# A change to a kernel

A Trainium2 kernel in raw Bass. Each change is traced through the code before it is run; then its result is given, and at the end why.

## The inputs

From the reference program:

~~~python
kernel_name = 'mk_xattn_ffn_d1_seqx_r4_236a9b'
_drawn_inputs = setup_inputs
def setup_inputs(seed: int=0):
    np.random.seed(seed)
    _w = jnp.asarray
    def _rec_inputs():
        import jax
        import jax.numpy as jnp
        _rk = jax.random.key(seed)
        x = -0.0002928 + 1 * jax.random.normal(jax.random.fold_in(_rk, 1), (2, 1024, 256), jnp.float32)
        _lenS = 1024 - jax.random.randint(jax.random.fold_in(_rk, 7), (2,), 0, max(1, 1024 // 4) + 1, jnp.int32)
        _lenS2 = 154 - jax.random.randint(jax.random.fold_in(_rk, 8), (2,), 0, max(1, 154 // 4) + 1, jnp.int32)
        _ctx_1024P = jax.random.normal(jax.random.fold_in(_rk, 11), (2, 16, 256), jnp.float32)
        _ctx_1024c = jax.random.dirichlet(jax.random.fold_in(_rk, 511), 0.3 * jnp.ones((16,), jnp.float32), (2, 154))
        _ctx_1024t = jnp.einsum('bsk,bkd->bsd', _ctx_1024c, _ctx_1024P)
        _ctx_1024t = _ctx_1024t * jax.lax.rsqrt(jnp.mean(jnp.square(_ctx_1024t)) + 1e-12) * 0.953939
        ctx_1024 = 0.000227908 + 0.99994 * (_ctx_1024t + 0.3 * jax.random.normal(jax.random.fold_in(_rk, 611), (2, 154, 256), jnp.float32))
        return (x, ctx_1024)
    x, ctx_1024 = _rec_inputs()
    def _L0_xattn_setup():
        import jax, jax.numpy as jnp
        import numpy as np
        HEADS = 16
        key = jax.random.key(seed)
        ks = jax.random.split(key, 6)
        b, n, m, dim = (2, 512, 128, 256)
        s = dim ** (-0.5)
        return {'x': jax.random.normal(ks[0], (b, n, dim), jnp.float32), 'mem': jax.random.normal(ks[1], (b, m, dim), jnp.float32), 'Wq': jax.random.normal(ks[2], (dim, dim), jnp.float32) * s, 'Wkv': jax.random.normal(ks[3], (dim, 2 * dim), jnp.float32) * s, 'Wout': jax.random.normal(ks[4], (dim, dim), jnp.float32) * s, 'bout': jnp.zeros((dim,), jnp.float32)}
    _L0_xattn_all = _L0_xattn_setup()
    _L0_xattn_in = {k: v for k, v in _L0_xattn_all.items() if k in ('Wq', 'Wkv', 'Wout', 'bout')}
    del _L0_xattn_all
    def _L0_ffn_setup():
        import jax, jax.numpy as jnp
        import numpy as np
        key = jax.random.key(seed)
        k0, k1, k2, k3 = jax.random.split(key, 4)
        B, S, D, F, E = (8, 512, 256, 512, 8)
        x = jax.random.normal(k0, (B, S, D), dtype=jnp.float32)
        Wg = jax.random.normal(k1, (D, E), dtype=jnp.float32) * 0.02
        W1 = jax.random.normal(k2, (E, D, F), dtype=jnp.float32) * 0.02
        W2 = jax.random.normal(k3, (E, F, D), dtype=jnp.float32) * 0.02
        return {'x': x, 'Wg': Wg, 'W1': W1, 'W2': W2}
    _L0_ffn_all = _L0_ffn_setup()
    _L0_ffn_in = {k: v for k, v in _L0_ffn_all.items() if k in ('Wg', 'W1', 'W2')}
    del _L0_ffn_all
    return {'x': x, 'ctx_1024': ctx_1024, 'L0_xattn_Wq': _L0_xattn_in['Wq'], 'L0_xattn_Wkv': _L0_xattn_in['Wkv'], 'L0_xattn_Wout': _L0_xattn_in['Wout'], 'L0_xattn_bout': _L0_xattn_in['bout'], 'L0_ffn_Wg': _L0_ffn_in['Wg'], 'L0_ffn_W1': _L0_ffn_in['W1'], 'L0_ffn_W2': _L0_ffn_in['W2']}
def setup_inputs(seed=0):
    import zlib
    import numpy as np
    out = dict(_drawn_inputs(seed))
    spreads = {'L0_xattn_bout': (0.0, 0.1)}
    factors = {'L0_ffn_Wg': 4.095, 'L0_ffn_W1': 3.907, 'L0_ffn_W2': 3.83}
    for name, (base, spread) in spreads.items():
        noise = np.random.default_rng([zlib.crc32(name.encode()), seed]).standard_normal(out[name].shape)
        drawn = base * np.exp(spread * noise) if base else spread * noise
        out[name] = jnp.asarray(drawn.astype(out[name].dtype))
    for name, factor in factors.items():
        out[name] = (out[name] * factor).astype(out[name].dtype)
    return out
~~~

## The kernel

This version passes the check below. Parts that the changes do not touch are left out, as marked.

~~~python
from contextlib import ExitStack
import concourse.bass as bass
from concourse import mybir
F32 = mybir.dt.float32
BF16 = mybir.dt.bfloat16
I32 = mybir.dt.int32
U32 = mybir.dt.uint32
U16 = mybir.dt.uint16
ALU = mybir.AluOpType
ACT = mybir.ActivationFunctionType
AX = mybir.AxisListType
P = 128
NB = 2
S = 1024
M = 154
D = 256
KT = D // P
H = 16
HD = D // H
NG = 4
GH = H // NG
J = M + S
JT = -(-J // P)
JP = JT * P
QT = S // P
T = NB * S
TT = T // P
E = 8
F = 512
FT = F // P
CAP = T // E
NS = (T + E * (P - 1)) // P + 1
SCALE = float(HD) ** -0.5
# ... lines 34 to 41 left out
RING = 4
NST = 3
NS = -(-NS // RING) * RING
NS_MOST = (T // P + E // 2) // RING * RING
NOWHERE = 1 << 20
KROWS = NPROD * HD
SROWS = KROWS + 2
VC = 32
# ... lines 50 to 55 left out
STEPS = []
# ... lines 57 to 63 left out
NSTEP = len(STEPS)
# ... lines 65 to 79 left out
        c0 = c
    return out
def halves(pieces):
    cut = min(range(1, len(pieces)), key=lambda i: abs(sum(p[2] - p[1] for p in pieces[:i]) - sum(p[2] - p[1] for p in pieces[i:])))
# ... lines 84 to 87 left out
def xattn_ffn(nc, x, ctx, Wq, Wkv, Wout, bout, Wg, W1, W2, out, rows_d, qd, kd, sums_d, recs_d, force_shift=False):
    es = ExitStack()
    with es:
        def sb(name, shape, dt=F32):
            return es.enter_context(nc.sbuf_tensor(name, shape, dt))
        def sem(name):
            return es.enter_context(nc.semaphore(name))
# ... lines 95 to 102 left out
        piece_f = sb("piece_f", [P, 2304])
# ... lines 104 to 106 left out
        c0 = GH * QT * 3
# ... lines 108 to 118 left out
        c0 = NB * KT * JP
        bias = mid[:, c0:c0 + D]
# ... lines 121 to 127 left out
        flat = flat_t[:, :]
# ... lines 129 to 133 left out
        c0 = WK0 + NB * 2 * D
# ... lines 135 to 141 left out
        ident = sb("ident", [P, P])
        ident_b = sb("ident_b", [P, P], BF16)
        tri = sb("tri", [P, P], BF16)
        heads = sb("heads", [P, P])
        same_e = sb("same_e", [P, P], BF16)
        prev_e = sb("prev_e", [P, P], BF16)
        before = sb("before", [P, P], BF16)
        ones_b = sb("ones_b", [P, P], BF16)
# ... lines 150 to 152 left out
        fcol = sb("fcol", [P, P])
        frow = sb("frow", [P, 4])
# ... lines 155 to 166 left out
        zeros_b = sb("zeros_b", [P, P], BF16)
        ps = es.enter_context(nc.psum_tensor("ps", [P, 4096], F32))
        def bank(i):
            return ps[:, 512 * i:512 * i + 512]
# ... lines 171 to 188 left out
        iota_made = sem("iota_made")
# ... lines 190 to 192 left out
        dve_step = sem("dve_step")
# ... lines 194 to 242 left out
        lg_ready = sem("lg_ready")
        lsub_done = sem("lsub_done")
# ... lines 245 to 256 stand in the diff
        idx_done = sem("idx_done")
# ... lines 258 to 285 left out
        VJ = [n for n, j in enumerate(JOBS) if j[0] == "v"]
# ... lines 287 to 295 left out
        def work(n):
            a = mid[:, work_at[0]:work_at[0] + n]
# ... lines 298 to 306 stand in the diff
        xs_sb = [work(XW) for _ in range(RING)]
# ... lines 308 to 311 left out
        NXT = 3
        HC = GH * HD
        on_sb = piece_f[:, 0:2 * 5 * HC].rearrange("p (a c) -> p a c", a=2)
        c0 = 2 * 5 * HC
        xt2_sb = piece_f[:, c0:c0 + NXT * 2 * D].rearrange("p (a n) -> p a n", a=NXT)
# ... lines 317 to 378 stand in the diff
            xr = x.rearrange("b (t p) d -> p (b t) d", p=P)
# ... lines 380 to 387 left out
            sp.dma_start(bias[:, :], bout.partition_broadcast(P)).then_inc(bias_in, 16)
# ... lines 389 to 434 left out
            def pack(g):
                b, k, pa = g // NG, g % NG // 2, g % 2
                for r in range(GH):
                    at = GH * HD * pa + HD * r
# ... lines 439 to 442 left out
            def spread(g):
# ... lines 444 to 449 left out
                for r in range(GH):
                    at = GH * HD * pa + HD * r
# ... lines 452 to 487 left out
            with sp.If(fl > 0):
                for u in range(RING):
                    sp.wait_ge(sent[u], 16 * (NS // RING))
        @blk.gpsimd
        def _(pool):
            nc.gpsimd.memset(ones_b[:, :], 1.0).then_inc(ones_made, 1)
            nc.gpsimd.memset(zeros_b[:, :], 0.0).then_inc(ones_made, 1)
            nc.gpsimd.memset(ident[:, :], 0.0).then_inc(ident_made, 1)
            pool.wait_ge(ident_made, 1)
            nc.gpsimd.affine_select(out=ident[:, :], in_=ident[:, :], compare_op=ALU.not_equal, fill=1.0,
                                    base=0, pattern=[[-1, P]], channel_multiplier=1).then_inc(ident_made, 1)
# ... lines 499 to 506 stand in the diff
                nc.gpsimd.memset(k_st[i][0:KROWS, :, J:JP].bitcast(F32), 0.0).then_inc(st_made, 1)
                made += 2
            pool.wait_ge(st_made, made)
            for i in range(2):
                nc.gpsimd.memset(v_st[i][:, 0:JT - 1, :, HD:HD + 1], 1.0).then_inc(st_made, 1)
                made += 1
            pool.wait_ge(st_made, made)
            for i in range(2):
                nc.gpsimd.memset(v_st[i][0:J - (JT - 1) * P, JT - 1, :, HD:HD + 1], 1.0).then_inc(st_made, 1)
# ... lines 516 to 519 left out
            nc.gpsimd.affine_select(out=tri[:, :], in_=tri[:, :], compare_op=ALU.is_ge, fill=NEG,
                                    base=0, pattern=[[-1, P]], channel_multiplier=1).then_inc(tri_made, 1)
# ... lines 522 to 540 left out
            for t in range(TT):
                nc.gpsimd.tensor_tensor(xres[:, t, :], xres[:, t, :], bias, ALU.add).then_inc(biased, 1)
            pool.wait_ge(vcopy_done, len(VJ))
            def scale(g):
                b, k, at = g // NG, g % NG // 2, GH * HD * (g % 2)
# ... lines 546 to 548 left out
                nc.gpsimd.tensor_tensor(pk[at:at + GH * HD, b, k, :], pk[at:at + GH * HD, b, k, :], den[at:at + GH * HD, :],
                                        ALU.mult).then_inc(scaled, 1)
                pool.wait_ge(scaled, g + 1)
            for g in range(2 * NG - 1):
                if g + 2 < 2 * NG:
# ... lines 554 to 560 stand in the diff
                nc.gpsimd.tensor_tensor(take_ix[u][:, :], slot_tok[:, bass.ds(k, 1)], zero1[:, :], ALU.add).then_inc(took, 1)
                pool.wait_ge(took, at)
                pool.sem_inc(index_there, 1)
                pool.indirect_dma_start(xs_sb[u], None, rows_d[:, :], bass.IndirectOffsetOnAxis(take_ix[u][:, :], 0),
                                        bounds_check=T - 1, oob_is_err=False).then_inc(xs_in[u], 16)
            out_rows = out.rearrange("b s d -> (b s) d")
            def give(u, k, at):
                pool.wait_ge(fy_done, k + 1 + 2)
                nc.gpsimd.tensor_tensor(give_ix[u][:, :], slot_tok[:, bass.ds(k, 1)], zero1[:, :], ALU.add).then_inc(took, 1)
                pool.wait_ge(took, at)
# ... lines 571 to 585 left out
            at = 2 * NS_MOST - RING
# ... lines 587 to 599 left out
        def _(act):
# ... lines 601 to 648 left out
            def exps(g0):
                for s in range(NSTEP):
                    c0 = STEPS[s][0][2]
                    c1 = STEPS[s][-1][2] + S - STEPS[s][-1][1]
                    for r in range(GH):
# ... lines 654 to 656 left out
                        nc.scalar.activation(pbuf[:, s % 2, r, c0:c1], st_ps[(s * GH + r) % NST][:, c0:c1], ACT.Exp,
                                             scale=SCALE).then_inc(exp_done, 1)
# ... lines 659 to 676 left out
            def normal(t):
                nc.scalar.activation((xn2a if t < QT else xn2b)[:, t % QT, :], xres[:, t, :], ACT.Identity,
                                     bias=shift2[:, t:t + 1], scale=rstd[:, t:t + 1]).then_inc(xn2s_done, 1)
# ... lines 680 to 700 left out
            root2(1, QT, QT)
# ... lines 702 to 706 left out
            nc.scalar.activation(warm[:, 2:3], ones_b[0:1, 0:1], ACT.Exp)
            act.wait_ge(lsub_done, 1)
# ... lines 709 to 715 stand in the diff
                e = act.value_load(r_texp[0:1, bass.ds(k, 1)], min_val=0, max_val=E - 1)
                act.wait_ge(fh_ready, k + 1)
                nc.scalar.copy(w1c_sb[pa], w1_sb[:, bass.ds(e * (KT * F), KT * F)]).then_inc(fw_done, 1)
            def ffn_x(pa, k):
                act.wait_ge(fx_ready, k + 1)
                act.wait_ge(fh_ready, k + 1)
                nc.scalar.copy(xT_sb[pa], bank(pa)[:, 0:D]).then_inc(fx_done, 1)
            def ffn_h(pa, k):
                act.wait_ge(fh_ready, k + 1 + 2)
                act.wait_ge(fy_ready, k + 1)
                nc.scalar.activation(hT_sb[pa], bank(2 + pa), ACT.Gelu).then_inc(fg_done, 1)
            def tiles(k, last):
                for u in range(RING):
                    nxt = u < RING - 1 or not last
# ... lines 730 to 746 left out
        def _(pe):
# ... lines 748 to 884 left out
            def wout(n):
                t, b = WTILES[n], WTILES[n] // QT
                for i in range(2):
                    at = (t % QT + i) * P
# ... lines 889 to 914 left out
            def flip(n, half):
                pe.wait_ge(last_raw, n + 1)
                for i in range(4):
                    at = (4 * half + i) * P
# ... lines 919 to 965 left out
            def keep_running(n):
                for _ in range(n):
                    nc.tensor.matmul(bank(4)[:, 0:P], ones_b[:, :], same_e[:, :], start=True, stop=True)
# ... lines 969 to 989 stand in the diff
                pe.wait_ge(fx_done, k + 1)
                for kk in range(KT):
                    last = nc.tensor.transpose(bank(pa)[:, kk * P:(kk + 1) * P], xs_sb[u][:, kk * P:(kk + 1) * P], ident[:, :])
                last.then_inc(fx_ready, 1)
            def ffn_w1(pa, k):
# ... lines 995 to 997 left out
                for c in range(FT):
                    for kk in range(KT):
                        last = nc.tensor.matmul(bank(2 + pa)[:, c * P:(c + 1) * P],
# ... lines 1001 to 1003 left out
            def ffn_w2(pa, k):
# ... lines 1005 to 1007 left out
                for kk in range(FT):
# ... lines 1009 to 1015 stand in the diff
                ffn_xt(0, k, nth)
# ... lines 1017 to 1035 left out
        def _(v):
            steps = [0]
            def seq(ins):
                steps[0] += 1
                ins.then_inc(dve_step, 1)
                v.wait_ge(dve_step, steps[0])
# ... lines 1042 to 1093 left out
            def indices(op, val):
                if op is None:
                    seq(nc.vector.tensor_copy(fcol[:, :], icol))
                    seq(nc.vector.tensor_copy(frow[:, 0:1], irow[:, :]))
                else:
                    seq(nc.vector.tensor_scalar(ic2, icol, val, None, op))
                    seq(nc.vector.tensor_scalar(ir2[:, :], irow[:, :], val, None, op))
# ... lines 1101 to 1127 stand in the diff
                    o = b * PER_B + m * PER_HALF
                    for c, (a, z) in enumerate([(o, o + 2), (o + 2, o + PER_HALF)]):
                        nc.vector.reduce_max(bpeak[:, b, m, c:c + 1], n2[:, a:z], AX.X).then_inc(bound_done, 1)
            def set_flag(b):
# ... lines 1132 to 1135 left out
                seq(nc.vector.tensor_tensor(bsum, bsum, job_bank(jn)[0:1, KT * P:2 * KT * P], ALU.mult))
                seq(nc.vector.reduce_max(bnd[0:1, 0:1], bsum, AX.X))
                nc.vector.tensor_scalar(flag[0:1, b:b + 1], bnd[0:1, 0:1], limit, None, ALU.is_gt).then_inc(flag_done, 1)
# ... lines 1139 to 1176 left out
            def take_maxima(pa, g0):
# ... lines 1178 to 1191 left out
                nc.vector.tensor_tensor(shift[:, :, :, 1].rearrange("p q h -> p h q"), mrow[:, :, :], hi,
                                        ALU.subtract).then_inc(sh_done[pa], 1)
# ... lines 1194 to 1199 left out
                nc.vector.reciprocal(recs_t[:, :], sums_t[:, :]).then_inc(recs_done, 1)
            def masks(g0):
# ... lines 1202 to 1207 stand in the diff
                        v.wait_ge(exp_done, (g0 * NSTEP + s) * GH + r + 1 + NST)
                        for (t, q0, c0) in STEPS[s]:
# ... lines 1210 to 1213 left out
                            a = pbuf[:, s % 2, r, c0:c0 + w]
                            last = nc.vector.scalar_tensor_tensor(a, a, 3.0e38, seen[:, off:off + w], ALU.min, ALU.mult)
# ... lines 1216 to 1280 left out
            means2(0, QT)
            x1_pair(4)
            x1_pair(5)
            refine2(0, 0, QT, True)
# ... lines 1285 to 1287 left out
                stats2(n)
# ... lines 1289 to 1410 stand in the diff
                if left is not None:
                    v.wait_ge(sent[u], left)
                nc.vector.scalar_tensor_tensor(y_sb[u], bank(6 + u % 2)[:, 0:D], slot_gate[:, bass.ds(k, 1)], xs_sb[u][:, D:XW],
                                               ALU.mult, ALU.add).then_inc(fy_done, 1)
# ... lines 1415 to 1433 left out
def kernel(**inputs):
# ... lines 1435 to 1439 left out
    for name in _INS:
        a = _np.ascontiguousarray(inputs[name])
        arrays[f"in_{name}"] = a
        args.append(nc.dram_tensor(f"in_{name}", a.shape, mybir.dt.from_np(a.dtype), kind="ExternalInput").ap())
    for i, (shape, dtype) in enumerate(_OUTS):
        args.append(nc.dram_tensor(f"out_{i}", shape, mybir.dt.from_np(_np.dtype(dtype)), kind="ExternalOutput").ap())
    for name, shape, dtype in _SCRATCH:
        args.append(nc.dram_tensor(name, shape, dtype, kind="Internal").ap())
# ... lines 1448 to 1450 left out
~~~

## The check

Each version is built for the chip and then run in the instruction-level simulator with its race detector on. The run must end, and the outputs must be finite and agree with the reference within bounds. A version can fail by a data race, a semaphore race, a deadlock, NaN or inf, wrong values, a read of memory that it has not written, or a refusal by the build. The simulator fills memory that was never written with NaN and refuses most reads of bytes that still belong to an earlier tile.

## Change 1, to the kernel above

~~~diff
--- before.py
+++ after.py
@@ -245,12 +245,23 @@
         lexp_done = sem("lexp_done")
         probs_done = sem("probs_done")
         pt_ready = sem("pt_ready")
+        cand_made = sem("cand_made")
         cnt_done = sem("cnt_done")
+        acnt_done = sem("acnt_done")
         tot_ready = sem("tot_ready")
         sel_done = sem("sel_done")
         selT_ready = sem("selT_ready")
-        hot_done = sem("hot_done")
+        ind_done = sem("ind_done")
+        tot_there = sem("tot_there")
+        tot_done = sem("tot_done")
+        n_ready = sem("n_ready")
+        size_done = sem("size_done")
         rank_ready = sem("rank_ready")
+        of_tile_done = sem("of_tile_done")
+        tile_v_done = sem("tile_v_done")
+        row_v_done = sem("row_v_done")
+        gate_v_done = sem("gate_v_done")
+        gates_ready = sem("gates_ready")
         texp_done = sem("texp_done")
         tile_made = sem("tile_made")
         slots_ready = sem("slots_ready")
@@ -298,9 +309,11 @@
             work_at[0] += n
             assert work_at[0] <= NB * NG * S
             return a
-        of_tile = work(TT * NS).rearrange("p (t n) -> p t n", t=TT)
-        hv = work(TT * 2 * NS).rearrange("p (t c n) -> p t c n", t=TT, c=2)
-        in_tile = [work(P) for _ in range(RING)]
+        of_tile = work(TT * NS // 2).bitcast(BF16).rearrange("p (t n) -> p t n", t=TT)
+        tile_v = work(TT * NS // 2).bitcast(BF16).rearrange("p (t n) -> p t n", t=TT)
+        row_v = work(TT * NS // 2).bitcast(BF16).rearrange("p (t n) -> p t n", t=TT)
+        gate_v = work(TT * 3 * NS // 2).bitcast(BF16).rearrange("p (t c n) -> p t c n", t=TT, c=3)
+        in_tile = [work(P // 2).bitcast(BF16) for _ in range(TT)]
         xT_sb = [work(D) for _ in range(2)]
         hT_sb = [work(F) for _ in range(2)]
         y_sb = [work(D) for _ in range(RING)]
@@ -317,62 +330,81 @@
         w1c_sb = [piece_f[:, i * KT * F:(i + 1) * KT * F] for i in range(2)]
         TE = TT * E
         route = [[v_st[i][:, :, :, :].rearrange("p t h c -> p (t h c)"), 0] for i in range(2)]
+        route.append([flat[:, 2 * QT * D:2 * QT * D + JT * GH * VC], 0])
         def rwork(i, n):
             buf, at = route[i]
             route[i][1] += n
             assert route[i][1] <= JT * GH * VC
             return buf[:, at:at + n]
         r_probs = rwork(0, TE)
-        r_max = rwork(0, TT)
-        r_PT = rwork(0, P)
-        r_junk = rwork(0, P)
-        r_eq = rwork(0, P)
-        r_sel = rwork(0, P)
+        r_keep = rwork(0, TE)
         r_one = rwork(0, P)
-        r_tmp = rwork(0, TE)
-        r_hot = rwork(0, TE)
-        r_te = rwork(1, TE)
-        r_inc = rwork(1, TE)
-        r_reset = rwork(1, TE)
+        r_int = rwork(0, P).bitcast(I32)
+        r_low = rwork(0, P)
+        r_key = [rwork(0, P) for _ in range(2)]
+        r_scan = rwork(0, P)
+        r_side = rwork(0, P)
+        r_order = rwork(0, P)
+        r_junk = [rwork(1, P // 2).bitcast(BF16) for _ in range(3)]
+        r_eq = rwork(2, P)
+        r_sel = rwork(1, P // 2).bitcast(BF16)
+        r_held = rwork(2, TE)
+        r_peak = rwork(2, TE)
+        r_hot = rwork(2, TE)
+        r_tmp = rwork(2, TE)
+        r_ind = rwork(1, TT * (E + 1) // 2).bitcast(BF16)
+        r_ind3 = r_ind.rearrange("p (e t) -> p e t", t=TT)
+        r_tot = rwork(1, P // 2).bitcast(BF16)
+        r_size = rwork(1, P // 2).bitcast(BF16)
+        r_max = rwork(1, TT)
+        r_base = rwork(1, 1)
         r_exp = rwork(1, NS)
-        r_i128 = rwork(1, 16)
-        r_e8 = rwork(1, E)
         r_nt = rwork(1, E)
         r_end = rwork(1, E)
         r_pos = rwork(1, TT)
-        r_any = rwork(1, TT)
+        r_up = rwork(1, TT)
+        r_lo = rwork(1, TT)
+        r_gint = rwork(1, TT).bitcast(I32)
         r_gate = rwork(1, TT)
-        r_tx = rwork(1, NS * E)
-        r_ge = [rwork(1, P // 2).bitcast(U16) for _ in range(3)]
-        r_key = [rwork(0, P // 2).bitcast(U16) for _ in range(2)]
-        r_low = rwork(1, P)
-        r_int = rwork(1, P).bitcast(I32)
-        r_hotb = rwork(1, TE // 2).bitcast(BF16)
-        r_posi = sb("r_posi", [P, 2, TT], I32)
-        r_posf = sb("r_posf", [P, 2, TT])
-        tok1 = sb("tok1", [P, TT])
+        r_gs = rwork(1, TT * 3 // 2).bitcast(BF16).rearrange("p (t c) -> p t c", t=TT)
+        r_mark = rwork(1, NS)
+        r_tilev = rwork(1, TT // 2).bitcast(BF16)
+        fcol_n = rwork(2, P // 2).bitcast(BF16)
+        r_tx = rwork(2, NS * E)
+        lower_e = rwork(2, P // 2).bitcast(BF16)
+        ident_2 = rwork(2, P // 2).bitcast(BF16)
         slot_tok = sb("slot_tok", [P, NS], U32)
         slot_gate = sb("slot_gate", [P, NS])
-        nowhere = sb("nowhere", [P, NS])
         more = sb("more", [P, 1], I32)
         take_ix = [sb(f"take_ix{i}", [P, 1], U32) for i in range(RING)]
         give_ix = [sb(f"give_ix{i}", [P, 1], U32) for i in range(RING)]
         zero1 = sb("zero1", [P, 1], U32)
         r_texp = sb("r_texp", [P, NS], I32)
         LOW = 14
+        TOP = LOW + 1
         SHIFTS = [list(range(14, -1, -2)), list(range(LOW - 2, -1, -2))]
+        STEPS_OF = [[float(1 << (sh + TOP)) for sh in SHIFTS[0]], [float(1 << sh) for sh in SHIFTS[1]]]
         ROUNDS = len(SHIFTS[0]) + len(SHIFTS[1])
+        TO_TILES = float(3 << 29)
+        APART = 4096.0
         jint = sb("jint", [P, 4], I32)
         digit = sb("digit", [P, ROUNDS, 4])
         cand = sb("cand", [P, 4])
         nxt = sb("nxt", [P, 4])
         ndig = sb("ndig", [P, 4])
-        cnt_b = sb("cnt_b", [P, 4], BF16)
-        lim = sb("lim", [P, 2])
-        warm = sb("warm", [1, 4])
-        rec = sb("rec", [P, 2, 4 * GH])
-        tok = sb("tok", [P, TT], I32)
-        slot_no = sb("slot_no", [P, NS], I32)
+        start_c = sb("start_c", [P, 2, 4])
+        cnt_d = sb("cnt_d", [P, 2], BF16)
+        cnt_a = sb("cnt_a", [P, 1], BF16)
+        eq_n = sb("eq_n", [P, 1], BF16)
+        lt_n = sb("lt_n", [P, 1], BF16)
+        offset_b = sb("offset_b", [P, 4], BF16)
+        same_h = sb("same_h", [P, P], BF16)
+        same_s = sb("same_s", [P, P], BF16)
+        prev_s = heads[:, 0:P // 2].bitcast(BF16)
+        unbefore = heads[:, P // 2:P].bitcast(BF16)
+        warm = sb("warm", [1, 5])
+        c0 = 2 * 5 * HC + NXT * 2 * D
+        rec = piece_f[:, c0:c0 + 2 * 4 * GH].rearrange("p (a g) -> p a g", a=2)
         blk = es.enter_context(nc.Block())
         @blk.sync
         def _(sp):
@@ -499,8 +531,6 @@
             nc.gpsimd.iota(icol, pattern=[[1, P]], base=0, channel_multiplier=0).then_inc(iota_made, 1)
             nc.gpsimd.iota(irow[:, :], pattern=[[0, 1]], base=0, channel_multiplier=1).then_inc(iota_made, 1)
             nc.gpsimd.iota(jint[:, :], pattern=[[1, 4]], base=0, channel_multiplier=0).then_inc(iota_made, 1)
-            nc.gpsimd.iota(tok[:, :], pattern=[[P, TT]], base=1, channel_multiplier=1).then_inc(iota_made, 1)
-            nc.gpsimd.iota(slot_no[:, :], pattern=[[P, NS]], base=NOWHERE, channel_multiplier=1).then_inc(iota_made, 1)
             made = 0
             for i in range(2):
                 nc.gpsimd.memset(v_st[i][:, :, :, :], 0.0).then_inc(st_made, 1)
@@ -554,7 +584,7 @@
                     pool.wait_ge(pv_done, (g + 1) * NSTEP + 2)
                     load_v(g % 2, (g + 2) // NG, (g + 2) % NG // 2)
                 scale(g)
-            pool.wait_ge(idx_done, 2)
+            pool.wait_ge(idx_done, 1)
             pool.wait_ge(rows_sent, 16 * 2 * (TT // 4))
             pool.wait_ge(lg_ready, TT)
             def take(u, k, at):
@@ -709,7 +739,21 @@
             nc.scalar.activation(r_probs, r_probs, ACT.Exp).then_inc(lexp_done, 1)
             act.sem_inc(fx_done, 2)
             act.sem_inc(fg_done, 2)
-            nc.scalar.activation(warm[:, 3:4], ones_b[0:1, 0:1], ACT.Gelu)
+            nc.scalar.activation(warm[:, 3:4], ones_b[0:1, 0:1], ACT.Sign)
+            def compare(i):
+                act.wait_ge(cand_made, i + 1)
+                c = start_c[:, 0, :] if i == 0 else start_c[:, 1, :] if i == len(SHIFTS[0]) else cand
+                nc.scalar.activation(r_side, r_key[0 if i < len(SHIFTS[0]) else 1], ACT.Sign, scale=-1.0, bias=c[:, 3:4],
+                                     accum_out=cnt_a[:, 0:1]).then_inc(acnt_done, 1)
+            with nc.allow_low_precision(reason="counts of at most 128"):
+                for i in range(ROUNDS):
+                    compare(i)
+                act.wait_ge(cand_made, ROUNDS + 1)
+                nc.scalar.activation(r_side, r_key[1], ACT.Sign, scale=-1.0, bias=cand[:, 0:1],
+                                     accum_out=lt_n[:, 0:1]).then_inc(acnt_done, 1)
+            nc.scalar.activation(warm[:, 4:5], ones_b[0:1, 0:1], ACT.Gelu)
+            act.wait_ge(of_tile_done, 1)
+            nc.scalar.activation(row_v, of_tile, ACT.Identity, scale=frow[:, 0:1]).then_inc(row_v_done, 1)
             act.wait_ge(texp_done, 2)
             act.wait_ge(w1_in, 16 * E)
             def ffn_w(pa, k):
@@ -969,21 +1013,49 @@
             pe.wait_ge(probs_done, 1)
             nc.tensor.transpose(bank(0)[:, 0:P], r_probs, ident[:, :]).then_inc(pt_ready, 1)
             for i in range(ROUNDS):
+                at = bank(1 + i % 2)[:, 0:3]
+                nc.tensor.matmul(at, ones_b[:, :], offset_b[:, 0:3], start=True, stop=False, skip_group_check=True)
                 pe.wait_ge(cnt_done, i + 1)
-                nc.tensor.matmul(bank(1)[:, 0:3], same_e[:, :], cnt_b[:, 0:3], start=True, stop=True).then_inc(tot_ready, 1)
+                nc.tensor.matmul(at[:, 0:2], same_e[:, :], cnt_d[:, 0:2], start=False, stop=True, skip_group_check=True)
+                pe.wait_ge(acnt_done, i + 1)
+                nc.tensor.matmul(at[:, 2:3], same_h[:, :], cnt_a[:, 0:1], start=False, stop=True,
+                                 skip_group_check=True).then_inc(tot_ready, 1)
+            at = bank(5)[:, 0:1]
+            nc.tensor.matmul(at, ones_b[:, :], offset_b[:, 3:4], start=True, stop=False, skip_group_check=True)
+            pe.wait_ge(acnt_done, ROUNDS + 1)
+            nc.tensor.matmul(at, same_h[:, :], lt_n[:, 0:1], start=False, stop=False, skip_group_check=True)
             pe.wait_ge(cnt_done, ROUNDS + 1)
-            nc.tensor.matmul(bank(1)[:, 0:1], same_e[:, :], cnt_b[:, 0:1], start=True, stop=True)
-            nc.tensor.matmul(bank(2)[:, 0:1], prev_e[:, :], cnt_b[:, 1:2], start=True, stop=True).then_inc(tot_ready, 1)
+            nc.tensor.matmul(at, same_h[:, :], eq_n[:, 0:1], start=False, stop=False, skip_group_check=True)
+            nc.tensor.matmul(at, prev_e[:, :], eq_n[:, 0:1], start=False, stop=True, skip_group_check=True).then_inc(tot_ready, 1)
             pe.wait_ge(sel_done, 1)
-            nc.tensor.transpose(bank(0)[:, 0:P], r_sel, ident[:, :]).then_inc(selT_ready, 1)
-            pe.wait_ge(hot_done, 1)
-            nc.tensor.matmul(bank(1)[:, 0:TE], before[:, :], r_hotb, start=True, stop=True)
-            nc.tensor.matmul(bank(2)[:, 0:TE], ones_b[:, :], r_hotb, start=True, stop=True).then_inc(rank_ready, 1)
-            keep_running(80)
+            nc.tensor.matmul(bank(6)[:, 0:P], r_sel, ident_2, start=True, stop=True).then_inc(selT_ready, 1)
+            pe.wait_ge(ind_done, 1)
+            nc.tensor.matmul(bank(2)[:, 0:P], r_ind[:, TT:], ones_b[:, :], start=True, stop=True).then_inc(tot_there, 1)
+            rank = bank(1)[:, 0:TE]
+            nc.tensor.matmul(rank, before[:, :], r_ind[:, TT:], start=True, stop=False, skip_group_check=True)
+            nc.tensor.matmul(rank, unbefore, r_ind[:, 0:TE], start=False, stop=False, skip_group_check=True)
+            pe.wait_ge(tot_done, 1)
+            nc.tensor.matmul(bank(0)[:, 0:1], same_s[:, :], r_tot[:, 0:1], start=True, stop=True)
+            nc.tensor.matmul(bank(0)[:, E:2 * E], r_tot, same_s[:, 0:TE:TT], start=True, stop=True).then_inc(n_ready, 1)
+            nc.tensor.matmul(rank, r_tot, prev_s, start=False, stop=False, skip_group_check=True)
+            pe.wait_ge(size_done, 1)
+            nc.tensor.matmul(rank, r_size, lower_e, start=False, stop=True, skip_group_check=True).then_inc(rank_ready, 1)
+            keep_running(20)
+            pe.wait_ge(tile_v_done, 1)
             for t in range(TT):
                 pe.wait_ge(tile_made, t + 1)
-                last = nc.tensor.matmul(bank(3)[:, 0:2 * NS], in_tile[t % RING], hv[:, t, :, :].rearrange("p c n -> p (c n)"),
-                                        start=(t == 0), stop=(t == TT - 1)).then_inc(slots_ready, 1)
+                if t == 0:
+                    pe.wait_ge(row_v_done, 1)
+                nc.tensor.matmul(bank(3)[:, 0:NS], in_tile[t], tile_v[:, t, :], start=(t == 0), stop=False, skip_group_check=True)
+                last = nc.tensor.matmul(bank(3)[:, 0:NS], in_tile[t], row_v[:, t, :], start=False, stop=(t == TT - 1),
+                                        skip_group_check=True)
+            last.then_inc(slots_ready, 1)
+            keep_running(40)
+            pe.wait_ge(gate_v_done, 1)
+            for t in range(TT):
+                last = nc.tensor.matmul(bank(5)[:, 0:3 * NS], in_tile[t], gate_v[:, t, :, :].rearrange("p c n -> p (c n)"),
+                                        start=(t == 0), stop=(t == TT - 1))
+            last.then_inc(gates_ready, 1)
             def ffn_xt(u, k, nth):
                 pa = u % 2
                 pe.wait_ge(xs_in[u], nth)
@@ -1009,7 +1081,7 @@
                     last = nc.tensor.matmul(bank(6 + pa)[:, 0:D], hT_sb[pa][:, kk * P:(kk + 1) * P],
                                             w2_sb[:, bass.ds(e * (FT * D) + kk * D, D)], start=(kk == 0), stop=(kk == FT - 1))
                 last.then_inc(fy_ready, 1)
-            keep_running(90)
+            keep_running(20)
             pe.wait_ge(w2_in, 16 * E)
             pe.wait_ge(texp_done, 2)
             def first(k, nth):
@@ -1101,27 +1173,34 @@
                     seq(nc.vector.tensor_copy(fcol[:, :], ic2))
                     seq(nc.vector.tensor_copy(frow[:, 0:1], ir2[:, :]))
             def head_constants():
-                v.wait_ge(iota_made, 5)
+                v.wait_ge(iota_made, 3)
                 v.wait_ge(ident_made, 2)
                 nc.vector.tensor_copy(ident_b[:, :], ident[:, :]).then_inc(pad_done, 1)
                 indices(ALU.logical_shift_right, 4)
                 nc.vector.tensor_scalar(heads[:, :], fcol[:, :], frow[:, 0:1], None, ALU.is_equal).then_inc(heads_made, 1)
                 v.wait_ge(heads_made, 1)
             def expert_constants():
-                indices(ALU.bitwise_and, E - 1)
-                seq(nc.vector.tensor_scalar(same_e[:, :], fcol[:, :], frow[:, 0:1], None, ALU.is_equal))
-                indices(ALU.logical_shift_right, 3)
-                seq(nc.vector.tensor_scalar(prev_e[:, :], fcol[:, :], frow[:, 0:1], None, ALU.is_gt))
-                seq(nc.vector.tensor_tensor(prev_e[:, :], prev_e[:, :], same_e[:, :], ALU.mult))
+                seq(nc.vector.tensor_copy(same_e[:, :], heads[:, :]))
             def order_constants():
                 indices(None, 0)
                 seq(nc.vector.tensor_scalar(before[:, :], fcol[:, :], frow[:, 0:1], None, ALU.is_gt))
+                seq(nc.vector.tensor_tensor(prev_e[:, :], before[:, :], same_e[:, :], ALU.mult))
                 seq(nc.vector.tensor_scalar(seen[:, :], fcol[:, :], frow[:, 0:1], None, ALU.is_ge))
             def digit_constants():
-                for i, sh in enumerate(SHIFTS[0] + SHIFTS[1]):
-                    nc.vector.tensor_scalar(digit[:, i, :], jint[:, :], float(1 << sh), None, ALU.mult).then_inc(dve_step, 1)
+                for i, w in enumerate(STEPS_OF[0] + STEPS_OF[1]):
+                    nc.vector.tensor_scalar(digit[:, i, :], jint[:, :], w, None, ALU.mult).then_inc(dve_step, 1)
                     steps[0] += 1
                 v.wait_ge(dve_step, steps[0])
+                seq(nc.vector.tensor_scalar(start_c[:, 0, :], digit[:, 0, :], -float(1 << LOW), None, ALU.add))
+                seq(nc.vector.tensor_scalar(start_c[:, 1, :], digit[:, len(SHIFTS[0]), :], 0.5, None, ALU.add))
+                seq(nc.vector.memset(offset_b[:, 0:2], 0.0))
+                seq(nc.vector.memset(offset_b[:, 2:4], float(T // (2 * P))))
+            def count_constants():
+                seq(nc.vector.tensor_scalar(same_h[:, :], same_e[:, :], -0.5, None, ALU.mult))
+                seq(nc.vector.tensor_scalar(unbefore, before[:, :], -1.0, None, ALU.mult))
+                for whole, cut in ((same_e[:, :], same_s[:, :]), (prev_e[:, :], prev_s)):
+                    seq(nc.vector.tensor_copy(cut[:, 0:TT], whole[:, 0:TT]))
+                    seq(nc.vector.tensor_tensor(cut[:, TT:], whole[:, TT:], whole[:, 0:TE - TT], ALU.subtract))
             def bound(b):
                 v.wait_ge(norm_done, PER_B * (b + 1))
                 for m in range(KT):
@@ -1202,6 +1281,8 @@
                 for s in range(1, NSTEP):
                     if g0 == 0 and s == NSTEP - 2:
                         digit_constants()
+                    if g0 == 1 and s == NSTEP - 1:
+                        count_constants()
                     if g0 > 0 and s == NSTEP - 2:
                         reciprocals(g0 - 1)
                     for r in range(GH):
@@ -1289,122 +1370,125 @@
             means2(QT, QT)
             refine2(1, QT, QT, True)
             scale_rows(range(8, 12), lambda t: xres[:, t, :], lambda t: xn2b[:, t - QT, :], xn2_done)
-            seq(nc.vector.tensor_copy(tok1[:, :], tok[:, :]))
-            seq(nc.vector.tensor_copy(nowhere[:, :], slot_no[:, :]))
+            seq(nc.vector.tensor_tensor(lower_e, before[:, :], prev_e[:, :], ALU.subtract))
+            seq(nc.vector.tensor_scalar(lower_e, lower_e, 1.0 / TT, None, ALU.mult))
+            seq(nc.vector.tensor_scalar(ident_2, ident_b[:, :], 2.0, None, ALU.mult))
             seq(nc.vector.memset(r_one, 1.0))
-            rs3 = r_reset.rearrange("p (e t) -> p e t", e=E)
-            seq(nc.vector.memset(r_reset, 1.0))
-            seq(nc.vector.memset(rs3[:, :, 0:1], 0.0))
-            seq(nc.vector.tensor_scalar(r_e8, fcol[:, 0:E], -1.0, float(E), ALU.mult, ALU.add))
-            seq(nc.vector.tensor_scalar(r_i128, fcol[:, 0:16], float(P), None, ALU.mult))
-            seq(nc.vector.tensor_copy(cand[:, :], digit[:, 0, :]))
+            kp3 = r_keep.rearrange("p (t e) -> p t e", e=E)
+            seq(nc.vector.memset(r_keep, 1.0))
+            seq(nc.vector.memset(kp3[:, :, 0:1], 0.0))
+            seq(nc.vector.memset(r_ind[:, 0:TT], 0.0))
+            seq(nc.vector.tensor_scalar(fcol_n, fcol[:, :], -1.0, None, ALU.mult))
+            seq(nc.vector.tensor_scalar(r_mark, fcol[:, 0:NS], float(P), TO_TILES, ALU.mult, ALU.add))
+            seq(nc.vector.tensor_scalar(r_tilev, fcol[:, 0:TT], float(P), float(T), ALU.mult, ALU.subtract))
             v.wait_ge(lg_ready, TT)
             lg = bank(7)[:, 0:TE].rearrange("p (t e) -> p t e", e=E)
-            pr = r_probs.rearrange("p (t e) -> p t e", e=E)
+            pr = r_probs.rearrange("p (e t) -> p t e", e=E)
             seq(nc.vector.reduce_max(r_max, lg, AX.X))
             nc.vector.tensor_tensor(pr, lg, r_max[:, :, None].broadcast_to([P, TT, E]), ALU.subtract).then_inc(lsub_done, 1)
             v.wait_ge(lexp_done, 1)
             seq(nc.vector.reduce_sum(r_max, pr, AX.X))
             seq(nc.vector.reciprocal(r_max, r_max))
-            nc.vector.tensor_tensor(pr, pr, r_max[:, :, None].broadcast_to([P, TT, E]), ALU.mult).then_inc(probs_done, 1)
+            nc.vector.scalar_tensor_tensor(pr, pr, 0.5, r_max[:, :, None].broadcast_to([P, TT, E]),
+                                           ALU.mult, ALU.mult).then_inc(probs_done, 1)
             v.wait_ge(pt_ready, 1)
-            seq(nc.vector.tensor_copy(r_PT, bank(0)[:, 0:P]))
-            bits = r_PT.bitcast(I32)
-            seq(nc.vector.tensor_scalar(r_int, bits, LOW, None, ALU.logical_shift_right))
-            seq(nc.vector.tensor_copy(r_key[0], r_int))
+            bits = bank(0)[:, 0:P].bitcast(I32)
+            seq(nc.vector.tensor_scalar(r_int, bits, LOW, TOP, ALU.logical_shift_right, ALU.logical_shift_left))
+            nc.vector.tensor_copy(r_key[0], r_int).then_inc(cand_made, 1)
+            v.wait_ge(cand_made, 1)
             i = 0
             for half, shifts in enumerate(SHIFTS):
+                c = start_c[:, half, :]
                 if half == 1:
-                    seq(nc.vector.scalar_tensor_tensor(r_eq, r_key[0], cand[:, 0:1], r_low, ALU.is_equal, ALU.mult))
-                    seq(nc.vector.tensor_scalar(r_sel, r_key[0], cand[:, 0:1], float((1 << LOW) + 1), ALU.is_gt, ALU.mult))
-                    seq(nc.vector.tensor_tensor(r_key[1], r_sel, r_eq, ALU.add))
-                    seq(nc.vector.tensor_scalar(cand[:, :], digit[:, i, :], 1.0, None, ALU.add))
-                for n, sh in enumerate(shifts):
-                    for j in range(1, 4):
-                        last = nc.vector.tensor_scalar(r_ge[j - 1], r_key[half], cand[:, j:j + 1], 0.0, ALU.is_ge, ALU.add,
-                                                       accum_out=cnt_b[:, j - 1:j])
+                    nc.vector.scalar_tensor_tensor(r_key[1], r_key[0], cand[:, 0:1], r_low, ALU.subtract, ALU.add).then_inc(cand_made, 1)
+                    v.wait_ge(cand_made, i + 1)
+                for n, w in enumerate(STEPS_OF[half]):
+                    for j in range(1, 3):
+                        last = nc.vector.tensor_scalar(r_junk[j], r_key[half], c[:, j:j + 1], 0.0, ALU.is_ge, ALU.add,
+                                                       accum_out=cnt_d[:, j - 1:j])
                     last.then_inc(cnt_done, 1)
                     if i == 0:
                         seq(nc.vector.tensor_scalar(r_int, bits, (1 << LOW) - 1, None, ALU.bitwise_and))
-                        seq(nc.vector.tensor_scalar(r_low, r_int, 1.0, None, ALU.add))
+                        seq(nc.vector.tensor_scalar(r_low, r_int, 1.0 - float(1 << LOW), None, ALU.add))
                     more_bits = n + 1 < len(shifts)
                     if more_bits:
-                        nc.vector.tensor_scalar(nxt[:, :], digit[:, i + 1, :], cand[:, 0:1], None, ALU.add).then_inc(dve_step, 1)
-                        steps[0] += 1
+                        seq(nc.vector.tensor_scalar(nxt[:, :], digit[:, i + 1, :], c[:, 0:1], None, ALU.add))
+                    else:
+                        seq(nc.vector.tensor_scalar(nxt[:, 0:1], c[:, 0:1], 0.5 * half, None, ALU.add))
                     v.wait_ge(tot_ready, i + 1)
-                    seq(nc.vector.tensor_scalar(ndig[:, 0:3], bank(1)[:, 0:3], float(CAP) - 0.5, 0.0, ALU.is_ge, ALU.add,
+                    seq(nc.vector.tensor_scalar(ndig[:, 0:3], bank(1 + i % 2)[:, 0:3], float(CAP) - 0.5, 0.0, ALU.is_ge, ALU.add,
                                                 accum_out=ndig[:, 3:4]))
-                    c = 4 if more_bits else 1
-                    seq(nc.vector.scalar_tensor_tensor(cand[:, 0:c], ndig[:, 3:4].broadcast_to([P, c]), float(1 << sh),
-                                                       (nxt if more_bits else cand)[:, 0:c], ALU.mult, ALU.add))
+                    k = 4 if more_bits else 1
+                    moved = nc.vector.scalar_tensor_tensor(cand[:, 0:k], ndig[:, 3:4].broadcast_to([P, k]), w, nxt[:, 0:k],
+                                                           ALU.mult, ALU.add)
+                    if more_bits or half == 1:
+                        moved.then_inc(cand_made, 1)
+                        v.wait_ge(cand_made, i + 2)
+                    else:
+                        seq(moved)
+                    c = cand
                     i += 1
             thr = cand[:, 0:1]
-            seq(nc.vector.tensor_scalar(r_junk, r_key[1], thr, 0.0, ALU.is_gt, ALU.add, accum_out=cnt_b[:, 0:1]))
-            nc.vector.tensor_scalar(r_eq, r_key[1], thr, 0.0, ALU.is_equal, ALU.add, accum_out=cnt_b[:, 1:2]).then_inc(cnt_done, 1)
+            nc.vector.tensor_scalar(r_eq, r_key[1], thr, 0.0, ALU.is_equal, ALU.add, accum_out=eq_n[:, 0:1]).then_inc(cnt_done, 1)
             v.wait_ge(cnt_done, ROUNDS + 1)
-            seq(nc.vector.tensor_tensor_scan(r_junk, r_one, r_eq, 0.0, ALU.mult, ALU.add))
+            seq(nc.vector.tensor_tensor_scan(r_scan, r_one, r_eq, 0.0, ALU.mult, ALU.add))
+            v.wait_ge(acnt_done, ROUNDS + 1)
+            seq(nc.vector.scalar_tensor_tensor(r_order, r_side, APART, r_scan, ALU.mult, ALU.add))
             v.wait_ge(tot_ready, ROUNDS + 1)
-            seq(nc.vector.tensor_copy(lim[:, 1:2], bank(2)[:, 0:1]))
-            seq(nc.vector.tensor_scalar(lim[:, 0:1], bank(1)[:, 0:1], -1.0, float(CAP), ALU.mult, ALU.add))
-            seq(nc.vector.tensor_tensor(lim[:, 0:1], lim[:, 0:1], lim[:, 1:2], ALU.subtract))
-            seq(nc.vector.scalar_tensor_tensor(r_eq, r_junk, lim[:, 0:1], r_eq, ALU.is_le, ALU.mult))
-            nc.vector.scalar_tensor_tensor(r_sel, r_key[1], thr, r_eq, ALU.is_gt, ALU.add).then_inc(sel_done, 1)
+            nc.vector.tensor_scalar(r_sel, r_order, bank(5)[:, 0:1], float(CAP), ALU.add, ALU.is_le).then_inc(sel_done, 1)
             v.wait_ge(selT_ready, 1)
-            t3 = r_tmp.rearrange("p (t e) -> p t e", e=E)
-            h3 = r_hot.rearrange("p (t e) -> p t e", e=E)
-            seq(nc.vector.tensor_copy(r_tmp, bank(0)[:, 0:P]))
-            seq(nc.vector.reduce_max(r_any, t3, AX.X))
-            seq(nc.vector.tensor_scalar(r_any, r_any, -1.0, 1.0, ALU.mult, ALU.add))
-            seq(nc.vector.tensor_tensor(t3, t3, r_any[:, :, None].broadcast_to([P, TT, E]), ALU.add))
-            seq(nc.vector.tensor_tensor(h3, t3, pr, ALU.mult))
-            seq(nc.vector.scalar_tensor_tensor(r_hot, r_tmp, -1.0, r_hot, ALU.add, ALU.add))
-            seq(nc.vector.reduce_max(r_gate, h3, AX.X))
-            seq(nc.vector.tensor_tensor(h3, h3, r_gate[:, :, None].broadcast_to([P, TT, E]), ALU.is_equal))
-            seq(nc.vector.tensor_tensor(h3, h3, r_e8[:, None, :].broadcast_to([P, TT, E]), ALU.mult))
-            seq(nc.vector.reduce_max(r_any, h3, AX.X))
-            seq(nc.vector.tensor_tensor(h3, h3, r_any[:, :, None].broadcast_to([P, TT, E]), ALU.is_equal))
-            nc.vector.tensor_copy(r_hotb, r_hot).then_inc(hot_done, 1)
-            v.wait_ge(hot_done, 1)
+            held3 = r_held.rearrange("p (t e) -> p t e", e=E)
+            peak3 = r_peak.rearrange("p (t e) -> p t e", e=E)
+            t3 = r_tmp.rearrange("p (e t) -> p t e", e=E)
+            seq(nc.vector.tensor_tensor(held3.bitcast(I32), bank(6)[:, 0:P].rearrange("p (e t) -> p t e", e=E).bitcast(I32), pr.bitcast(I32),
+                                        ALU.bitwise_or))
+            seq(nc.vector.tensor_tensor_scan(r_peak, r_keep, r_held, 0.0, ALU.mult, ALU.max))
+            nc.vector.tensor_tensor(r_ind3[:, 1:, :].rearrange("p e t -> p t e"), peak3,
+                                    peak3[:, :, E - 1:E].broadcast_to([P, TT, E]), ALU.is_equal).then_inc(ind_done, 1)
+            v.wait_ge(ind_done, 1)
+            seq(nc.vector.tensor_tensor(r_hot, r_ind[:, TT:], r_ind[:, 0:TE], ALU.subtract))
+            v.wait_ge(tot_there, 1)
+            nc.vector.tensor_copy(r_tot, bank(2)[:, 0:P]).then_inc(tot_done, 1)
+            v.wait_ge(tot_done, 1)
+            seq(nc.vector.tensor_scalar(r_gint, peak3[:, :, E - 1].bitcast(I32), (1 << 30) - 1, None, ALU.bitwise_and))
+            v.wait_ge(n_ready, 1)
+            seq(nc.vector.tensor_scalar(r_base, bank(0)[:, 0:1], P / 2 - 0.5, TO_TILES, ALU.add, ALU.add))
+            nc.vector.tensor_scalar(r_size, zeros_b[:, :], r_base, TO_TILES, ALU.add, ALU.subtract).then_inc(size_done, 1)
+            v.wait_ge(size_done, 1)
+            seq(nc.vector.tensor_scalar(r_nt, bank(0)[:, E:2 * E], P / 2 - 0.5, TO_TILES, ALU.add, ALU.add))
             v.wait_ge(rank_ready, 1)
-            te3 = r_te.rearrange("p (e t) -> p e t", e=E)
-            in3 = r_inc.rearrange("p (e t) -> p e t", e=E)
-            seq(nc.vector.tensor_copy(te3, bank(2)[:, 0:TE].rearrange("p (t e) -> p e t", e=E)))
-            seq(nc.vector.tensor_tensor_scan(r_inc, r_reset, r_te, 0.0, ALU.mult, ALU.add))
-            jk = r_junk.rearrange("p (e t) -> p e t", e=E)
-            seq(nc.vector.tensor_tensor(jk, in3[:, :, TT - 1:TT].broadcast_to([P, E, TT]),
-                                        r_i128[:, None, :].broadcast_to([P, E, TT]), ALU.is_gt))
-            seq(nc.vector.reduce_sum(r_nt, jk, AX.X))
+            seq(nc.vector.tensor_tensor(r_tmp, bank(1)[:, 0:TE], r_hot, ALU.mult))
+            seq(nc.vector.reduce_sum(r_pos, t3, AX.X))
+            seq(nc.vector.tensor_scalar(r_up, r_pos, -(P / 2 - 0.5), TO_TILES, ALU.add, ALU.add))
+            nc.vector.tensor_tensor(of_tile, r_up[:, :, None].broadcast_to([P, TT, NS]), r_mark[:, None, :].broadcast_to([P, TT, NS]),
+                                    ALU.is_equal).then_inc(of_tile_done, 1)
+            seq(nc.vector.scalar_tensor_tensor(r_lo, r_up, TO_TILES, r_pos, ALU.subtract, ALU.subtract))
+            v.wait_ge(of_tile_done, 1)
+            nc.vector.tensor_tensor(tile_v, of_tile, r_tilev[:, :, None].broadcast_to([P, TT, NS]), ALU.mult).then_inc(tile_v_done, 1)
+            for t in range(TT):
+                nc.vector.tensor_scalar(in_tile[t], fcol_n, r_lo[:, t:t + 1], None, ALU.is_equal).then_inc(tile_made, 1)
+            seq(nc.vector.tensor_scalar(r_nt, r_nt, TO_TILES, 1.0 / P, ALU.subtract, ALU.mult))
             seq(nc.vector.tensor_tensor_scan(r_end, r_one[:, 0:E], r_nt, 0.0, ALU.mult, ALU.add))
-            seq(nc.vector.tensor_tensor(r_nt, r_end, r_nt, ALU.subtract))
-            seq(nc.vector.tensor_scalar(r_nt, r_nt, float(P), None, ALU.mult))
-            seq(nc.vector.tensor_tensor(in3, in3, te3, ALU.subtract))
-            seq(nc.vector.tensor_tensor(in3, in3, r_nt[:, :, None].broadcast_to([P, E, TT]), ALU.add))
-            seq(nc.vector.tensor_tensor(t3, bank(1)[:, 0:TE].rearrange("p (t e) -> p t e", e=E),
-                                        r_inc.rearrange("p (e t) -> p t e", e=E), ALU.add))
-            seq(nc.vector.tensor_tensor(t3, t3, h3, ALU.mult))
-            seq(nc.vector.reduce_sum(r_pos, t3, AX.X))
-            seq(nc.vector.tensor_copy(r_posi[:, 0, :], r_pos))
-            seq(nc.vector.tensor_scalar(r_posi[:, 1, :], r_posi[:, 0, :], P.bit_length() - 1, None, ALU.logical_shift_right))
-            seq(nc.vector.tensor_scalar(r_posi[:, 0, :], r_posi[:, 0, :], P - 1, None, ALU.bitwise_and))
-            seq(nc.vector.tensor_copy(r_posf[:, :, :], r_posi[:, :, :]))
-            seq(nc.vector.tensor_tensor(of_tile, r_posf[:, 1, :, None].broadcast_to([P, TT, NS]),
-                                        fcol[:, None, 0:NS].broadcast_to([P, TT, NS]), ALU.is_equal))
-            seq(nc.vector.tensor_tensor(hv[:, :, 0, :], of_tile, tok1[:, :, None].broadcast_to([P, TT, NS]), ALU.mult))
-            seq(nc.vector.tensor_tensor(hv[:, :, 1, :], of_tile, r_gate[:, :, None].broadcast_to([P, TT, NS]), ALU.mult))
-            for t in range(TT):
-                if t >= RING:
-                    v.wait_ge(slots_ready, t - RING + 1)
-                nc.vector.tensor_scalar(in_tile[t % RING], fcol[:, :], r_posf[:, 0, t:t + 1], None, ALU.is_equal).then_inc(tile_made, 1)
+            v.wait_ge(slots_ready, 1)
+            nc.vector.tensor_scalar(slot_tok[:, :], bank(3)[:, 0:NS], float(T), None, ALU.add).then_inc(idx_done, 1)
             tx = r_tx.rearrange("p (j e) -> p j e", e=E)
             seq(nc.vector.tensor_tensor(tx, r_end[:, None, :].broadcast_to([P, NS, E]),
                                         fcol[:, 0:NS, None].broadcast_to([P, NS, E]), ALU.is_le))
             seq(nc.vector.reduce_sum(r_exp, tx, AX.X))
             nc.vector.tensor_scalar(r_texp[:, :], r_exp, float(E - 1), None, ALU.min).then_inc(texp_done, 1)
             nc.vector.tensor_scalar(more[:, :], r_end[:, E - 1:E], float(NS_MOST), None, ALU.is_gt).then_inc(texp_done, 1)
-            v.wait_ge(slots_ready, TT)
-            nc.vector.tensor_copy(slot_gate[:, :], bank(3)[:, NS:2 * NS]).then_inc(idx_done, 1)
-            seq(nc.vector.scalar_tensor_tensor(nowhere[:, :], bank(3)[:, 0:NS], 0.0, nowhere[:, :], ALU.is_equal, ALU.mult))
-            nc.vector.scalar_tensor_tensor(slot_tok[:, :], bank(3)[:, 0:NS], -1.0, nowhere[:, :], ALU.add, ALU.add).then_inc(idx_done, 1)
+            gate = r_gint.bitcast(F32)
+            seq(nc.vector.tensor_copy(r_gs[:, :, 0], gate))
+            seq(nc.vector.tensor_tensor(r_gate, gate, r_gs[:, :, 0], ALU.subtract))
+            seq(nc.vector.tensor_copy(r_gs[:, :, 1], r_gate))
+            seq(nc.vector.tensor_tensor(r_gs[:, :, 2], r_gate, r_gs[:, :, 1], ALU.subtract))
+            nc.vector.tensor_tensor(gate_v, of_tile[:, :, None, :].broadcast_to([P, TT, 3, NS]),
+                                    r_gs[:, :, :, None].broadcast_to([P, TT, 3, NS]), ALU.mult).then_inc(gate_v_done, 1)
+            v.wait_ge(gates_ready, 1)
+            seq(nc.vector.tensor_scalar(slot_gate[:, :], bank(5)[:, 0:NS], 2.0, None, ALU.mult))
+            for part in range(1, 3):
+                seq(nc.vector.scalar_tensor_tensor(slot_gate[:, :], bank(5)[:, part * NS:(part + 1) * NS], 2.0, slot_gate[:, :],
+                                                   ALU.mult, ALU.add))
             def ffn_y(u, k, nth, left):
                 v.wait_ge(fy_ready, k + 1 + 2)
                 v.wait_ge(xs_in[u], nth)
~~~

### Trace

1. The diff in order.
 - Semaphores: `hot_done` goes; `cand_made`, `acnt_done`, `ind_done`, `tot_there`, `tot_done`, `n_ready`, `size_done` and others come.
 - Work space: `of_tile`, `tile_v`, `row_v`, `gate_v` and 16 `in_tile` become bf16 in `mid`.
 - Route space: a third route in `flat[:, 4096:5376]`; `rec` moves into `piece_f`; `prev_s` and `unbefore` move into `heads`.
 - Pool: two iotas go; `idx_done` wait becomes 1.
 - ACT: sign counts and `row_v`.
 - PE: count rounds on banks 1 and 2, then banks 5, 6, 2, 1, 0, 3, 5.
 - DVE: new constants, threshold search, ranks, slots, gates.

2. Space. NS = 3064//128 + 1 = 24. Route limit is 10*4*32 = 1280. Route 0: 128 each for probs, keep, one, int, low, scan, side, order plus 256 for keys = 1280, exactly legal. Route 1 sums to 649, route 2 to 1024. `rec` starts at 640 + 1536 = 2176 and ends at 2208, below 2304; `w1c_sb` ends at 2048. `work` now takes 576 + 576 + 1024 = 2176 words before `xT_sb`, against 1664; its assert guards the rest, though its start is unprinted. Dedicated tiles shrink slightly.

3. Does the cand_made chain hang? Rounds are 8 + 7 = 15. The key copy gives 1. Rounds 0 to 6 increment and wait `i + 2`, reaching 8. Round 7 uses `seq(moved)`. The second key gives 9, where the wait is `i + 1` with i = 8. Rounds 8 to 14 reach 16. ACT waits i + 1 up to 15, then 16. PE waits `cnt_done` and `acnt_done` up to 15, then 16 each; each engine feeds the next without a cycle.

4. Can PE's early offset matmul strike a bank under read? In round i it starts bank 1 + i%2 before `cnt_done` i + 1. PE has by then passed `cnt_done` i, which DVE issued after round i-2's read completed under `seq`. DVE may be reading round i-1, in the other bank. Closed. `cnt_d`, `cnt_a` and `cand` are rewritten only after `tot_ready`, which follows both readers.

5. Count arithmetic. Sign sum s = below - above for a row; at-or-above is 64 - s/2. The 16 rows give 1024 - Σs/2; `ones_b` by 8.0 over 128 partitions is 1024, and `same_h` is -0.5. Sums up to 128 are exact in bf16. Half 0 candidates sit 2^14 under multiples of 2^15, so no ties. Keys reach about 0x7E000000, below 2^31, with 16 significant bits, exact in fp32.

6. Half 1: `cand` ends at K*2^15 - 2^14. Keys equal to K give 2^14 + low + 1 - 2^14, namely 1 to 2^14; others fall outside. Candidates start at j*4096 + 0.5; the last `nxt` adds 0.5, so the threshold is an exact key. Bank 5 becomes 1024 - (lt - gt)/2 - eq/2 + earlier eq = gt + earlier eq. `r_order` is ±4096 or 0 plus the inclusive scan, and the test `<= CAP` selects every greater key and the first ties.

7. Layout. `pr` is now expert-major, so transposed row n is e*16 + t. `same_e` copies `heads`, built from index >> 4, which matches. `prev_e` needs `same_e` before `order_constants`; later uses need `fcol` plain, consistent with that order, but the calls are unprinted.

8. Can the OR make inf? Bank 6 holds 2.0, 0x40000000. Half probabilities are at most about 0x3F000000; the OR is about 0x7F000000, finite. The mask 2^30 - 1 recovers the half. `r_keep` zero resets the max at each token. `r_ind` is 1 from the first maximum on; its block 0 is memset, so the difference is one-hot with the lowest expert on ties.

9. Ranks. `r_ind` totals are at most 128, exact in bf16. `before` minus its shifted form counts earlier rows; `prev_s` differences earlier tiles; `same_s` gives expert sizes. 3<<29 lies in [2^30, 2^31), where fp32 spacing is 128. N + 63.5 rounds to ceil: N = 0 gives 0, 1 gives 128, 128 gives 128. `lower_e` is 1/16 across 16 rows, giving the base.
 Position - 63.5 rounds to floor: 127 gives 0, 128 gives 128. `r_lo` is minus the remainder and matches `fcol_n`.

10. Slots. `tile_v` carries t*128 - 2048 and `row_v` carries p, both bf16-exact. Adding 2048 gives the token; an empty slot gives 2048, above `bounds_check=T - 1`. The gate uses three bf16 parts, doubled at the end, restoring step 8's half.

11. PSUM after the search. DVE reads bank 6 before `ind_done`, on which the next PE write waits. Bank 2's copy precedes `tot_done`; bank 0 is read after `n_ready` while PE writes bank 1. Two `start=True` matmuls in bank 0 use disjoint columns; the Trainium skill's PSUM page says such a start clears bits, not data. Bank 3 is read before `gate_v_done`, and PE waits for that before the FFN. Bank 5's later read meets only banks 0 to 4, 6 and 7. The DVE reads take at most one tensor from PSUM; the bank 5 threshold is a pointer scalar, which that page does not count.

12. ACT's `row_v` waits `of_tile_done`; PE waits `row_v_done` and `tile_v_done`, and 16 separate `in_tile` buffers remove the old recycle wait. `iota_made` has three increments left and the wait is 3. `idx_done` has one increment and follows `slot_tok`. `slot_gate` is read by DVE itself after `seq`.

13. Aliases. `heads` is overwritten in `masks(1)`'s last step. `bound` waits `norm_done`, and mask code waits on exponentials downstream of PE, so norm work already issued is done; whether any later `heads` reader exists is unprinted. The earlier owner of `flat[4096:5376]` is likewise unprinted. `more` now follows `idx_done`; PE and ACT wait `texp_done` 2, while the Pool load lies in left-out lines.

14. Weighing: counts, arithmetic and banks all close. The riskiest new access is the overwrite of `heads` and the third route; the printed ordering through `exp_done`, and the late position after `lg`-phase work, support it without printing every reader. A failure there would be a race or wrong values. The forecast is a pass.

Verdict before the run: it passes the check (chance of passing: 77 in 100).

### Result

The version passed the check. It also gave the right result on a Trainium2 chip.

## Why change 1 passed

A near version failed with a data race:

~~~text
PsumBankConflict: PSUM bank conflict (core 0): PE WRITE(ps) and the earlier DVE READ(ps) both use PSUM bank 7, partitions 0-31, and nothing orders them: the earlier instruction is DVE instruction #677 and engine PE is only synchronized with DVE instructions through #674.
[cut]
~~~

From that version to this one:

~~~diff
--- before.py
+++ after.py
@@ -386,5 +386,5 @@
         STEPS_OF = [[float(1 << (sh + TOP)) for sh in SHIFTS[0]], [float(1 << sh) for sh in SHIFTS[1]]]
         ROUNDS = len(SHIFTS[0]) + len(SHIFTS[1])
-        TO_TILES = float(1 << 30)
+        TO_TILES = float(3 << 29)
         APART = 4096.0
         jint = sb("jint", [P, 4], I32)
@@ -1054,5 +1054,5 @@
             pe.wait_ge(gate_v_done, 1)
             for t in range(TT):
-                last = nc.tensor.matmul(bank(7)[:, 0:3 * NS], in_tile[t], gate_v[:, t, :, :].rearrange("p c n -> p (c n)"),
+                last = nc.tensor.matmul(bank(5)[:, 0:3 * NS], in_tile[t], gate_v[:, t, :, :].rearrange("p c n -> p (c n)"),
                                         start=(t == 0), stop=(t == TT - 1))
             last.then_inc(gates_ready, 1)
@@ -1486,7 +1486,7 @@
                                     r_gs[:, :, :, None].broadcast_to([P, TT, 3, NS]), ALU.mult).then_inc(gate_v_done, 1)
             v.wait_ge(gates_ready, 1)
-            seq(nc.vector.tensor_scalar(slot_gate[:, :], bank(7)[:, 0:NS], 2.0, None, ALU.mult))
+            seq(nc.vector.tensor_scalar(slot_gate[:, :], bank(5)[:, 0:NS], 2.0, None, ALU.mult))
             for part in range(1, 3):
-                seq(nc.vector.scalar_tensor_tensor(slot_gate[:, :], bank(7)[:, part * NS:(part + 1) * NS], 2.0, slot_gate[:, :],
+                seq(nc.vector.scalar_tensor_tensor(slot_gate[:, :], bank(5)[:, part * NS:(part + 1) * NS], 2.0, slot_gate[:, :],
                                                    ALU.mult, ALU.add))
             def ffn_y(u, k, nth, left):
~~~

The easiest place to break is the gate evacuation. The reads that fill `slot_gate` come after `gates_ready` and signal only `dve_step`, through `seq`; no printed PE wait follows them. Pool's `idx_done` wait of 1 is met by the earlier `slot_tok` write, so takes and the FFN can start while DVE still reads the gate bank. Before this change, the `slot_gate` copy carried one of the two `idx_done` increments that Pool waited for.

What keeps it right is `nc.tensor.matmul(bank(5)[:, 0:3 * NS], ...)`. The printed FFN writes `bank(pa)`, `bank(2 + pa)` and `bank(6 + pa)`, and `keep_running` writes bank 4, so none touches bank 5. Its earlier use, the threshold, is read before `sel_done`, which PE waits for.

The near version put the gates in bank 7, where `ffn_w2` writes for `pa` = 1. The message names a PE write and DVE read #677 in bank 7, with PE ordered only through #674: likely the third `slot_gate` read, and the `gate_v` product behind `gate_v_done`. The rule is the message's, and the Trainium skill's PSUM page agrees: two engines on one bank and quadrant need ordering. The other changed line, `TO_TILES`, touches no bank and orders nothing, so it cannot remove this conflict. It matters for values: with `1 << 30`, a position of 0 less 63.5 falls below 2^30, where the fp32 spacing is 64, and rounds to 64 below the tile's mark. The simulator and the chip run both passed.

The trace in hindsight. The forecast was right. Step 11 decided it: "Bank 5's later read meets only banks 0 to 4, 6 and 7" is the fact the near version lacks.

Step 14 is false in "the late position after `lg`-phase work": `lower_e`, `ident_2` and `fcol_n`, all in the third route, are written before `v.wait_ge(lg_ready, TT)`, and `heads` is overwritten earlier still, in the mask code. Step 14 also ranks these aliases as riskiest, though the near run failed at the gate bank.

Steps 7 and 13 rested on left-out lines: the order of the constant calls, other readers of `heads`, the earlier owner of the third route, and Pool's load of `more`. The pass settles these doubts for the run schedule.

To carry over. When a PSUM evacuation is moved out from behind the semaphore that releases the next phase, list the banks which other engines write or read in that phase, and check that the late read's bank is not among them or that a wait orders the two.
